# A change to a kernel

A Trainium2 kernel in raw Bass. Each change is traced through the code before it is run; then its result is given, and at the end why.

## The inputs

From the reference program:

~~~python
kernel_name = 'mk_adaln_d1_jaxref_r4_b2df3d'
~~~

The reference program's inputs, by name, type and shape:

~~~text
L0_attn_x: float32 [2, 2048, 256]
L0_attn_Wq: float32 [256, 256]
L0_attn_bq: float32 [256]
L0_attn_Aq: float32 [8, 256]
L0_attn_Bq: float32 [256, 8]
L0_attn_Wk: float32 [256, 256]
L0_attn_bk: float32 [256]
L0_attn_Ak: float32 [8, 256]
L0_attn_Bk: float32 [256, 8]
L0_attn_Wv: float32 [256, 256]
L0_attn_bv: float32 [256]
L0_attn_Av: float32 [8, 256]
L0_attn_Bv: float32 [256, 8]
L0_attn_Wo: float32 [256, 256]
L0_attn_bo: float32 [256]
L0_attn_Ao: float32 [8, 256]
L0_attn_Bo: float32 [256, 8]
L0_ffn_gate_w: float32 [8, 256]
L0_ffn_shared_gate: float32 [512, 256]
L0_ffn_shared_up: float32 [512, 256]
L0_ffn_shared_down: float32 [256, 512]
L0_ffn_r_gate: float32 [8, 512, 256]
L0_ffn_r_up: float32 [8, 512, 256]
L0_ffn_r_down: float32 [8, 256, 512]
L0_c: float32 [2, 256]
L0_wmod: float32 [256, 1536]
~~~

## The kernel

This version passes the check below. Parts that the changes do not touch are left out, as marked.

~~~python
from contextlib import ExitStack
import numpy as np
import concourse.bass as bass
from concourse import mybir
F32 = mybir.dt.float32
BF16 = mybir.dt.bfloat16
U32 = mybir.dt.uint32
ALU = mybir.AluOpType
ACT = mybir.ActivationFunctionType
AX = mybir.AxisListType
P = 128
B, S, D = 2, 2048, 256
H, DH = 16, 16
R = 8
LORA_SCALE = 2.0
F, E = 512, 8
T = B * S
HALF = D // P
FC = F // P
CH = 512
NCH = T // CH
CPB = S // CH
TPC = CH // P
NT = T // P
KT = S // P
NH = B * H
NTILE = NT + E - 1
NSLOT = NTILE * P
ZERO = 3
EPS = 1e-5
AHEAD = 2
HROWS = 4 * DH
LROWS = 2 * DH
# ... lines 34 to 47 stand in the diff
def wait(eng, semaphore, n):
    if not isinstance(n, int) or n > 0:
        eng.wait_ge(semaphore, n)
class Region:
    def __init__(self, nc, start, end):
        self.nc, self.at, self.end = nc, start, end
    def __call__(self, name, shape, dt=F32):
        size = int(np.prod(shape[1:])) * (2 if dt == BF16 else 4)
        t = self.nc.alloc_sbuf_tensor_at(name, shape, dt, offset=self.at)
        self.at += -(-size // 32) * 32
        assert self.at <= self.end, name
        return t
class Steps:
    def __init__(self, eng, sem):
        self.eng, self.sem, self.count, self.loop = eng, sem, 0, None
    def __call__(self, ins):
        ins.then_inc(self.sem, 1)
        self.count += 1
        self.eng.wait_ge(self.sem, self.count if self.loop is None else self.loop + self.count)
    def turns(self, index, per):
        self.loop, self.first = index * per, self.count
# ... lines 69 to 74 stand in the diff
    with ExitStack() as ctx:
        def sem(name):
            return ctx.enter_context(nc.semaphore(name))
        ps = ctx.enter_context(nc.psum_tensor("ps", [P, 8, 512], F32))
        def scratch(name, shape, dt=F32):
            return nc.dram_tensor(name, shape, dt, kind="Internal").ap()
        qk_dram = scratch("qk_parts", (2, 3, B * D, S), BF16)
        o_dram = scratch("head_out", (NH, P, CH))
        rl_dram = scratch("inverse_sums", (NH * CPB, CH))
# ... lines 84 to 86 left out
        xs_dram = scratch("sorted_in", (NSLOT, XW))
        top = nc.sbuf_usable_end // 32 * 32
        queries_at = top - NB * 2 * 2 * HS
        expert_bytes = E * 4 * (2 * HALF * F + FC * D)
        experts_at = top - expert_bytes
        held = Region(nc, -(-nc.sbuf_base // 32) * 32, experts_at)
        ident = held("ident", [P, P])
        eps = held("eps", [P, 1])
        woT = held("woT", [P, HALF, D])
        gateT = held("gateT", [P, HALF, E])
        rowmod = held("rowmod", [P, B, 4, D])
# ... lines 98 to 102 left out
        zero_row = held("zero_row", [P, XW])
        sums = held("sums", [P, CH])
        tags = held("tags", [P, NT + 1, TAGS])
        iotas = held("iotas", [P, E + NT + NTILE])
        stage_at = held.at
        r = Region(nc, stage_at, experts_at)
        v_all = r("v_all", [P, NT, D])
        order = ((NH - 2) % NB, (NH - 3) % NB, (NH - 1) % NB)
        vs = {n: r(f"vs{n}", [P, KT, 32]) for n in order[:2]}
        k_high, k_low = {}, {}
        for n in order:
            k_high[n], k_low[n] = r(f"k_high{n}", [P, S], BF16), r(f"k_low{n}", [P, S], BF16)
        vs[order[2]] = r(f"vs{order[2]}", [P, KT, 32])
        mb = buffers("mb", [KT, 2, P], BF16, r, NB)
# ... lines 117 to 123 stand in the diff
        q_low = buffers("q_low", [P, HS], BF16, r, NB)
        r = Region(nc, experts_at, queries_at)
        cT = r("cT", [P, HALF, B])
        cS = r("cS", [P, HALF, B])
        cB = r("cB", [P, HALF, B, P])
        wmod = r("wmod", [P, HALF, 6 * D])
# ... lines 130 to 136 left out
        gtmp_at = r.at
        x_t = buffers("x_t", [P, TPC, D], F32, r)
        xn = buffers("xn", [P, TPC, D], F32, r)
        hT = buffers("hT", [P, HALF, CH], F32, r)
        qf = buffers("qf", [P, CH], F32, r, UQ)
        parts = buffers("parts", [P, 3, CH], BF16, r, UQ)
# ... lines 143 to 148 stand in the diff
        loA = r("loA", [R, 4, D])
        loB = r("loB", [R, 4, D])
        r = Region(nc, experts_at, top)
        rgT = r("rgT", [P, E, HALF, F])
        ruT = r("ruT", [P, E, HALF, F])
        rdT = r("rdT", [P, E, FC, D])
        late_at = experts_at - 4 * (P + NT * E)
        r = Region(nc, late_at, experts_at)
        before = r("before", [P, P])
        logits = r("logits", [P, NT, E])
        r = Region(nc, stage_at, late_at)
        h2T = r("h2T", [P, HALF, T])
        after_h2T = r.at
        o_in, l_in, x_in = [], [], []
        for u in range(2):
            o_in.append(r(f"o_in{u}", [P, HALF, CH]))
            l_in.append(r(f"l_in{u}", [P, HALF, CH]))
            x_in.append(r(f"x_in{u}", [P, TPC, D]))
        x1 = buffers("x1", [P, TPC, D], F32, r)
        h2 = buffers("h2", [P, TPC, D], F32, r)
        h2Tc = buffers("h2Tc", [P, HALF, CH], F32, r)
# ... lines 170 to 172 left out
        r = Region(nc, after_h2T, late_at)
        sgate = buffers("sgate", [P, CH], F32, r)
# ... lines 175 to 234 left out
        s_v = sem("s_v")
        s_vbank_free = sem("s_vbank_free")
        s_stack = [sem(f"s_stack{p}") for p in range(NB)]
        s_rows = sem("s_rows")
        s_ones = sem("s_ones")
# ... lines 240 to 245 stand in the diff
        s_exp_free = sem("s_exp_free")
        s_prob_free = sem("s_prob_free")
        s_head = sem("s_head")
        s_hstore = sem("s_hstore")
        s_expert = sem("s_expert")
        s_zero = sem("s_zero")
# ... lines 252 to 301 left out
        def hold(eng):
            eng.sem_inc(s_hold, 1)
# ... lines 304 to 307 left out
        rows = lambda dram, t, n: dram[bass.ds(t * P, n * P), :].rearrange("(t p) d -> p t d", p=P)
# ... lines 309 to 311 left out
        def moments(dve, step, g, u, nth):
            dve.wait_ge(s_x[u], 16 * (nth + 1))
# ... lines 314 to 320 left out
        def normalize(dve, step, g, u):
            dve.wait_ge(s_std, g + 1)
            step(dve.reciprocal(std[:], std[:]))
            wait(dve, s_xn_free, g - 1)
# ... lines 325 to 328 left out
        def setup_sync(sp):
            for dst, src in first_loads[:-1]:
                sp.dma_start(dst[:], src).then_inc(s_const, 16)
            sp.dma_start(wT[:], io["wT"]).then_inc(s_wT, 16)
            sp.dma_start(x_t[1][:], rows(io["x"], TPC, TPC)).then_inc(s_x[1], 16)
            dst, src = first_loads[-1]
            sp.dma_start(dst[:], src).then_inc(s_bv, 16)
            sp.wait_ge(s_norm, 1)
            sp.dma_start(x_t[0][:], rows(io["x"], 2 * TPC, TPC)).then_inc(s_x[0], 16)
            sp.dma_start(wmod[:, :, 512:], io["wmod"][:, :, 512:]).then_inc(s_wrow, 16)
        def setup_scalar(act):
            act.dma_start(x_t[0][:], rows(io["x"], 0, TPC)).then_inc(s_x[0], 16)
            act.dma_start(wmod[:, :, 0:512], io["wmod"][:, :, 0:512]).then_inc(s_wmod, 16)
# ... lines 342 to 360 left out
        def setup_vector(dve, step):
            step(dve.memset(eps[:], EPS))
            dve.memset(ones[:], 1.0)
            step(dve.memset(zero_row[:, 0:D], 0.0))
            dve.sem_inc(s_eps, 1)
# ... lines 366 to 368 left out
            dve.tensor_scalar(bqk[:, 0:2], bqk_in[:, 0:2], 0.25, None, ALU.mult)
# ... lines 370 to 372 left out
            for m in range(4):
                dst = wqkv[:, m] if m < 3 else woT[:]
                w = dve.scalar_tensor_tensor(dst.rearrange("p k d -> p (k d)"), ps[:, 4 + m, :], LORA_SCALE,
                                             wT[:, m].rearrange("p k d -> p (k d)"), ALU.mult, ALU.add)
            w.then_inc(s_weff, 1)
            dve.wait_ge(s_mcol, 1)
            step(dve.tensor_copy(colmod[:].rearrange("p v k b -> p (v k b)"), ps[:, 2, 0:2 * HALF * B]))
            dve.tensor_scalar(colmod[:, 1], colmod[:, 1], 1.0, None, ALU.add).then_inc(s_colmod, 1)
            moments(dve, step, 1, 1, 0)
# ... lines 382 to 397 stand in the diff
        def project_sync(sp):
            def load(g, u):
                sp.dma_start(x_t[u][:], rows(io["x"], g * TPC, TPC)).then_inc(s_x[u], 16)
            def store(g, b, j):
                for o in range(UQ):
                    half = o % 2
                    sp.wait_ge(s_qf_free, UQ + UQ * g + o + 1)
                    dst = qk_dram[o // 2].rearrange("s (b c) t -> c s b t", b=B)
                    sp.dma_start(dst[half * P:(half + 1) * P, :, bass.ds(b, 1), bass.ds(j * CH, CH)].squeeze(2),
                                 parts[o][:]).then_inc(s_parts[o], 16)
            with sp.Fori(0, CPB // 2) as i:
# ... lines 409 to 415 left out
            for o in range(UQ):
                sp.wait_ge(s_parts[o], 16 * (CPB + 1))
            sp.wait_ge(s_rows, 1)
            stack(sp, (0, 0))
            store(CPB, 1, 0)
            stack(sp, (0, 1))
            for dst, src in late_loads:
                sp.dma_start(dst[:], src).then_inc(s_late, 16)
            store(CPB + 1, 1, 1)
            stack(sp, (0, 2))
            for dst, name in ((wgT, "wgT"), (wuT, "wuT"), (wdT, "wdT")):
                sp.dma_start(dst[:], io[name]).then_inc(s_shared, 16)
            for g in range(CPB + 2, NCH):
                store(g, 1, g % CPB)
        BESIDE = {CPB: 2, CPB + 1: 8, CPB + 2: 11, CPB + 3: PAIRS - 21}
        def units_beside(g):
            if g not in BESIDE:
                return iter(()), [0] * 7
            first = sum(n for c, n in BESIDE.items() if c < g)
            n = BESIDE[g]
            share = [0, 0, 0, 0, 0, 0, n] if g == CPB else [n * (i + 1) // 7 - n * i // 7 for i in range(7)]
# ... lines 437 to 443 stand in the diff
                for k in range(HALF):
                    for t in range(TPC):
                        mm = pe.transpose(ps[:, k, t * P:(t + 1) * P], xn[u][:, t, k * P:(k + 1) * P], ident[:])
                mm.then_inc(s_xn_free, 1)
            def qk(g, u, o):
# ... lines 449 to 461 left out
            def chunk(g, u):
                static = isinstance(g, int)
                units, share = units_beside(g if static else None)
                def beside(step):
                    for _ in range(share[step]):
                        max_pair(pe, (0, 0), next(units))
# ... lines 468 to 481 left out
        def project_scalar(act):
            act.sem_inc(s_qbank_free, AHEAD)
            for o in range(UQ):
                act.sem_inc(s_parts[o], 16)
            act.wait_ge(s_colmod, 1)
            def modulate(g, u, b):
                act.wait_ge(s_xn_free, g + 1)
                wait(act, s_v, 1 + 2 * (g - 1))
# ... lines 490 to 493 left out
            def take(g, o):
                bank, scale = 2 + o % 2, 0.25 if o < 2 else 1.0
                act.wait_ge(s_unit, UQ * g + o + 1)
                act.wait_ge(s_qf_free, UQ * g + o + 1)
                act.activation(qf[o][:], ps[:, bank, :], ACT.Identity, bias=bqk[:, o:o + 1], scale=scale)
                act.wait_ge(s_parts[o], 16 * (g + 1))
                act.activation(parts[o][:, 0, :], ps[:, bank, :], ACT.Identity, bias=bqk[:, o:o + 1],
                               scale=scale).then_inc(s_qbank_free, 1)
            def middle(g, o):
                act.wait_ge(s_rest, UQ * g + o + 1)
                act.copy(parts[o][:, 1, :], rest[o][:]).then_inc(s_mid, 1)
# ... lines 505 to 517 left out
            modulate(0, 0, 0)
            with act.Fori(0, CPB // 2) as i:
                for u in range(2):
                    chunk(2 * i + u, u, (2 * i + u + 1) // CPB, True, True)
            for g in range(CPB, NCH):
                chunk(g, g % 2, 1, g + 1 < NCH, g + 2 < NCH)
# ... lines 524 to 530 stand in the diff
                                  ps[:, 7, :].rearrange("p (c d) -> p c d", d=D),
                                  bv_row[:].unsqueeze(1).to_broadcast([P, 2, D]), ALU.add).then_inc(s_vbank_free, 1)
            def chunk(g, u, nth, more2):
                units, share = units_beside(g if isinstance(g, int) else None)
# ... lines 535 to 541 stand in the diff
                v(g, 0)
                beside(3)
                if more2:
                    normalize(dve, step, g + 2, u)
                beside(4, 5)
                v(g, 1)
                beside(6)
            with dve.Fori(0, CPB // 2) as i:
# ... lines 550 to 552 left out
            step.close(CPB // 2, 4)
            for g in range(CPB, NCH):
                chunk(g, g % 2, g // 2, g + 2 < NCH)
        def project_gpsimd(pool, step):
            for p in range(NB):
# ... lines 558 to 561 left out
            pool.sem_inc(s_rows, 1)
            pool.sem_inc(s_qf_free, UQ)
            def remainder(g, o):
                pool.wait_ge(s_qbank_free, AHEAD + UQ * g + o + 1)
                pool.tensor_tensor(rest[o][:], qf[o][:], parts[o][:, 0, :], ALU.subtract).then_inc(s_rest, 1)
            def last_part(g, o):
                pool.wait_ge(s_mid, UQ * g + o + 1)
                pool.tensor_tensor(parts[o][:, 2, :], rest[o][:], parts[o][:, 1, :],
                                   ALU.subtract).then_inc(s_qf_free, 1)
# ... lines 571 to 579 left out
        num = lambda h: NB * h[0] + h[1]
        nth = lambda h: h[0] + h[1] // NB
        buf = lambda h: h[1] % NB
        plus = lambda h, k: (h[0], h[1] + k)
        def sum_halves(b):
            n, w = P // 2, CH // 2
            pairs = slice(b * n, (b + 1) * n)
            return [(sums[h * n:(h + 1) * n, b * w:(b + 1) * w], pairs, slice(h * w, (h + 1) * w))
                    for h in range(2)]
        def fetch_sums(sp, b):
            sp.wait_ge(s_hstore, 16 * (H * (b + 1) + 1))
            for dst, pairs, cols in sum_halves(b):
                sp.dma_start(dst, o_dram.rearrange("n (j r) t -> (n j) r t", r=32)[pairs, DH, cols]
                             ).then_inc(s_sums, 16)
        def store_inverse(sp, b):
            sp.wait_ge(s_rl, b + 1)
            for src, pairs, cols in sum_halves(b):
                sp.dma_start(rl_dram[pairs, cols], src).then_inc(s_rlst, 16)
        def invert(dve, b):
            mine = sums[:, b * CH // 2:(b + 1) * CH // 2]
            dve.wait_ge(s_sums, 32 * (b + 1))
            dve.reciprocal(mine, mine).then_inc(s_rl, 1)
        def stack(sp, h):
            p = buf(h)
            mine = bass.ds(num(h) * DH, DH)
            q_parts, k_parts = qk_dram[0], qk_dram[1]
            for u in range(2):
                first, cols = u * HROWS, slice(u * HS, (u + 1) * HS)
                for part in range(2):
                    at = slice(first + part * 2 * DH, first + (part + 1) * 2 * DH)
                    sp.dma_start(q_high[p][at, :], q_parts[0:2, mine, cols]).then_inc(s_stack[p], 16)
                    sp.dma_start(k_high[p][at, :], k_parts[part:part + 1].to_broadcast([2, B * D, S])[:, mine, :]
                                 ).then_inc(s_stack[p], 16)
                for n, (q_part, k_part) in enumerate(((2, 0), (0, 2))):
                    at = slice(first + n * DH, first + (n + 1) * DH)
                    sp.dma_start(q_low[p][at, :], q_parts[q_part, mine, cols]).then_inc(s_stack[p], 16)
                    sp.dma_start(k_low[p][at, :], k_parts[k_part, mine, :]).then_inc(s_stack[p], 16)
# ... lines 617 to 625 stand in the diff
                        sp.dma_start(q_low[p][row:row + 1, :].rearrange("a (t c) -> a t c", t=HT),
                                     mb[p][u * HT:(u + 1) * HT, m, :]).then_inc(s_mrows[p], 16)
            def head_store(h):
                sp.wait_ge(s_head, num(h) + 1)
                sp.dma_start(o_dram[bass.ds(num(h), 1)].squeeze(0), head_out[:]).then_inc(s_hstore, 16)
            def turn(h, last):
                if last >= 2:
                    sp.wait_ge(s_score, 2 * KT * num(h))
# ... lines 634 to 640 stand in the diff
            maxima((0, 0))
            maxima((0, 1))
            for n in range(1, NH):
                turn((0, n), NH - 1 - n)
            sp.wait_ge(s_rlst, 32)
            sp.wait_ge(s_prob_free, AHEAD + KT * (NH - 1))
            merge_load(sp, 0, 0, 0, 0)
# ... lines 648 to 678 stand in the diff
            pe.wait_ge(s_vbank_free, 1 + 2 * NCH)
            def scores(h, kt, i):
                p = buf(h)
                if kt == 0 and i == 0:
                    pe.wait_ge(s_mrows[p], 64 * (nth(h) + 2))
                pe.wait_ge(s_exp_free, 2 * KT * num(h) + 2 * kt + i + 1)
                for n, (keys, queries) in enumerate(((k_high[p], q_high[p]), (k_low[p], q_low[p]))):
                    for u in range(2):
                        mine = slice(u * HROWS, u * HROWS + (LROWS + 2 if n else HROWS))
                        mm = pe.matmul(ps[:, 2 * i + u, :], keys[mine, kt * P:(kt + 1) * P],
                                       queries[mine, i * CH:(i + 1) * CH], start=(n == 0), stop=(n == 1))
                mm.then_inc(s_score, 1)
            def weigh(h, kt):
                if kt == 0:
                    pe.wait_ge(s_vs, num(h) + 1)
                    pe.wait_ge(s_head, num(h))
                pe.wait_ge(s_exp_free, AHEAD + 2 * KT * num(h) + 2 * kt + 2)
                for j in range(CPB):
                    mm = pe.matmul(ps[32 * j:32 * j + 32, 7, :], vs[buf(h)][:, kt, :],
                                   prob[:, kt % 2, j * CH:(j + 1) * CH], start=(kt == 0), stop=(kt == KT - 1))
                mm.then_inc(s_prob_free, 1)
            def turn(h, after):
                for kt in range(1, KT + 1 if after else KT):
                    this = (h, kt) if kt < KT else (plus(h, 1), 0)
                    following = (h, kt + 1) if kt + 1 < KT else (plus(h, 1), kt + 1 - KT)
                    first, who = LEAD + 2 * (kt - 1), plus(h, 1)
                    if first >= PAIRS:
                        first, who = first - PAIRS, plus(h, 2)
                    beside = after >= (1 if who == plus(h, 1) else 2)
# ... lines 708 to 715 stand in the diff
                    if after or kt + 1 < KT:
                        scores(*following, 0)
                if not after:
                    weigh(h, KT - 1)
            pe.wait_ge(s_rows, 1)
# ... lines 721 to 723 left out
            for n in range(2 * B):
                for k in range(HALF):
                    mm = pe.matmul(ps[:, n, :], cB[:, k, n // 2, :],
                                   wmod[:, k, (n % 2 + 1) * 512:(n % 2 + 2) * 512], start=(k == 0), stop=(k == 1))
                mm.then_inc(s_mrow, 1)
                for m in range(n * LEAD // 4, (n + 1) * LEAD // 4):
                    if m:
                        max_pair(pe, (0, 1), m)
            pe.wait_ge(s_mod, 4)
            scores((0, 0), 0, 0)
            scores((0, 0), 0, 1)
# ... lines 735 to 772 stand in the diff
            act.sem_inc(s_hstore, 16)
            def exps(n, kt):
                act.wait_ge(s_prob_free, KT * n + kt + 1)
                for half in range(2):
                    act.wait_ge(s_score, 2 * KT * n + 2 * kt + half + 1)
                    act.activation(prob[:, kt % 2, :].rearrange("p (u c n) -> p u c n", u=2, c=2)[:, :, half, :],
                                   ps[:, 2 * half:2 * half + 2, :], ACT.Exp).then_inc(s_exp_free, 1)
            def head_copy(n):
# ... lines 781 to 795 stand in the diff
            pool.tensor_copy(zero_row[:, D:XW], tags[:, NT, :]).then_inc(s_ones, 1)
            pool.wait_ge(s_ones, 1)
            pool.wait_ge(s_vbank_free, 1 + 2 * NCH)
            def stage(h):
# ... lines 800 to 828 stand in the diff
            for k in range(HALF):
                heads = o_dram[bass.ds(b * H + k * (H // HALF), H // HALF)]
                rows_of = heads[:, bass.ds(32 * j, 32), :]
                sp.dma_start(o_in[u][:, k, :], rows_of[:, 0:DH, :]).then_inc(s_oin[u], 16)
                inv = rl_dram.rearrange("(n j) t -> n j t", j=CPB)[bass.ds(b * H + k * (H // HALF), H // HALF)]
                sp.dma_start(l_in[u][:, k, :], inv[:, bass.ds(j, 1), :].to_broadcast(
                    [H // HALF, DH, CH])).then_inc(s_oin[u], 16)
        def merge_load_x(sp, g, u):
            sp.dma_start(x_in[u][:], rows(io["x"], g * TPC, TPC)).then_inc(s_xin[u], 16)
        def merge_sync(sp):
            load = lambda *chunk: merge_load(sp, *chunk)
            def following(g, u, b, j):
                sp.wait_ge(s_op, g + 1)
                load(g + 2, u, b, j)
                sp.wait_ge(s_x1, g + 1)
                merge_load_x(sp, g + 2, u)
                store(g, u)
            def store(g, u):
                sp.wait_ge(s_x1, g + 1)
                sp.dma_start(rows(x1_dram, g * TPC, TPC), x1[u][:]).then_inc(s_x1st[u], 16)
            sp.wait_ge(s_head, NH)
# ... lines 850 to 853 left out
            sp.dma_start(before[:], io["before"]).then_inc(s_before, 16)
# ... lines 855 to 860 left out
            with sp.Fori(1, NCH // 2 - 1) as i:
                for u in range(2):
                    following(2 * i + u, u, (i + 1) // 2, (i + 1) % 2 * 2 + u)
            store(NCH - 2, 0)
            store(NCH - 1, 1)
        GATE_BANK = (4, 0)
        DOWN_BANK = (6, 2)
        RANK_BANK = 6
        def gate_up(pe, g, fc):
            bank = GATE_BANK[fc % 2]
            pe.wait_ge(s_gu_free, FC * g + fc + 1)
            for w, at in ((wgT, bank), (wuT, bank + 1)):
                for k in range(HALF):
                    mm = pe.matmul(ps[:, at, :], w[:, k, fc * P:(fc + 1) * P],
                                   h2T[:, k, bass.ds(g * CH, CH)], start=(k == 0), stop=(k == 1))
            mm.then_inc(s_gu, 1)
        def route_ranks(pe):
            pe.wait_ge(s_before, 16)
            pe.wait_ge(s_oh, 1)
            for k, counted in enumerate((before, ones)):
                mm = pe.matmul(ps[:, RANK_BANK, k * NT * E:(k + 1) * NT * E], counted[:],
                               onehot[:].rearrange("p t e -> p (t e)"), start=True, stop=True)
            mm.then_inc(s_rank, 1)
        OUT_BANK = (0, 5)
# ... lines 885 to 891 stand in the diff
                for t in range(TPC):
                    for k in range(HALF):
                        mm = pe.matmul(ps[:, OUT_BANK[u] + t // 2, t % 2 * D:(t % 2 + 1) * D],
                                       o_in[u][:, k, t * P:(t + 1) * P],
                                       woT[:, k, :], start=(k == 0), stop=(k == 1))
                mm.then_inc(s_op, 1)
            def turn(g, u):
                pe.wait_ge(s_h2, g + 1)
                pe.wait_ge(s_h2T, g + 1)
                for k in range(HALF):
                    for t in range(TPC):
                        mm = pe.transpose(ps[:, 2 + k, t * P:(t + 1) * P], h2[u][:, t, k * P:(k + 1) * P], ident[:])
                mm.then_inc(s_h2_free, 1)
            def route_logits(g, u):
                pe.wait_ge(s_h2T, g + 2)
                pe.wait_ge(s_lg, g + 1)
                for t in range(TPC):
                    for k in range(HALF):
                        mm = pe.matmul(ps[:, 7, t * E:(t + 1) * E], h2Tc[u][:, k, t * P:(t + 1) * P],
# ... lines 911 to 925 left out
            pe.sem_inc(s_gu_free, AHEAD)
# ... lines 927 to 936 left out
        def merge_vector(dve, step):
            def divide(g, u, nth):
                dve.wait_ge(s_oin[u], 64 * (nth + 1))
                dve.tensor_tensor(o_in[u][:], o_in[u][:], l_in[u][:], ALU.mult).then_inc(s_on, 1)
            def residual(g, u, nth, b):
                dve.wait_ge(s_op, g + 1)
                dve.wait_ge(s_x1st[u], 16 * (nth + 1))
# ... lines 944 to 947 left out
                dve.tensor_tensor(x1[u][:], x1[u][:], x_in[u][:], ALU.add).then_inc(s_x1, 1)
# ... lines 949 to 956 left out
            def normalize2(g, u, nth):
                dve.wait_ge(s_std2, g + 1)
                step(dve.reciprocal(std2[:], std2[:]))
                wait(dve, s_h2_free, g - 1)
                dve.wait_ge(s_h2st[u], 16 * (nth + 1))
# ... lines 962 to 965 left out
            for u in range(2):
                dve.sem_inc(s_x1st[u], 16)
                dve.sem_inc(s_h2st[u], 16)
# ... lines 969 to 971 left out
            dve.wait_ge(s_hstore, 16 * (NH + 1))
# ... lines 973 to 988 left out
        def merge_gpsimd(pool, step):
            def bias(g, u, nth, b):
                pool.wait_ge(s_xin[u], 16 * (nth + 1))
                hold(pool)
                pool.tensor_tensor(x_in[u][:], x_in[u][:], gbo[:, bass.ds(b, 1), :].to_broadcast([P, TPC, D]),
                                   ALU.add).then_inc(s_xb, 1)
            def modulate(g, u, b):
# ... lines 996 to 1000 left out
                pool.tensor_tensor(h2[u][:], h2[u][:], rowmod[:, bass.ds(b, 1), 1, :].to_broadcast(
                    [P, TPC, D]), ALU.add).then_inc(s_h2, 1)
# ... lines 1003 to 1013 left out
        def merge_scalar(act):
            act.sem_inc(s_h2T, 1)
            act.sem_inc(s_lg, 1)
# ... lines 1017 to 1019 left out
            def take(g, u):
                act.wait_ge(s_h2, g + 1)
                act.dma_start(rows(h2_dram, g * TPC, TPC), h2[u][:]).then_inc(s_h2st[u], 16)
# ... lines 1023 to 1027 left out
            def take_logits(g):
                act.wait_ge(s_lgp, g + 1)
                act.copy(logits[:, bass.ds(TPC * g, TPC), :].rearrange("p t e -> p (t e)"),
                         ps[:, 7, 0:TPC * E]).then_inc(s_lg, 1)
# ... lines 1032 to 1052 left out
        def shared_hidden(dve, g, u, fc):
            dve.wait_ge(s_silu, FC * g + fc + 1)
            if fc == 0:
                wait(dve, s_y, g - 1)
            dve.tensor_tensor(hid[u][:, fc, :], sgate[fc % 2][:], ps[:, GATE_BANK[fc % 2] + 1, :],
                              ALU.mult).then_inc(s_gu_free, 1)
        def route_vector(dve, step):
# ... lines 1060 to 1085 left out
            need, p, q, at = (segs[:, k, :] for k in range(4))
# ... lines 1087 to 1104 left out
            dve.tensor_scalar(tile_e[:], tile_f[:], float(E - 1), None, ALU.min).then_inc(s_route, 1)
# ... lines 1106 to 1108 left out
        def shared_sync(sp):
# ... lines 1110 to 1113 left out
            def load(g, u):
                sp.dma_start(xr[u][:], rows(x1_dram, g * TPC, TPC)).then_inc(s_xr[u], 16)
            def token_rows(i, u):
                wait(sp, s_scat[u], 16 * i)
                sp.dma_start(sc_x[u][:, 0:D], h2_dram[bass.ds((NSC * i + u) * P, P), :]).then_inc(s_scx[u], 16)
# ... lines 1119 to 1122 left out
            def store(g, u):
                sp.wait_ge(s_x2, g + 2)
                sp.dma_start(rows(x2_dram, g * TPC, TPC), xr[u][:]).then_inc(s_x2st[u], 16)
# ... lines 1126 to 1140 left out
        def scatter_gpsimd(pool, step):
            pool.wait_ge(s_route, 1)
            pool.wait_ge(s_sig, 1)
            pool.wait_ge(s_zero, 16 * (NTILE // ZERO + 1))
# ... lines 1145 to 1157 left out
        def shared_tensor(pe):
            def down(g, u):
                pe.wait_ge(s_gu_free, AHEAD + FC * (g + 1))
# ... lines 1161 to 1188 left out
        def shared_vector(dve, step):
# ... lines 1190 to 1192 left out
            def residual(g, u, nth, b):
# ... lines 1194 to 1197 left out
                dve.wait_ge(s_xr[u], 16 * (nth + 1))
                dve.tensor_tensor(xr[u][:], xr[u][:], ymod[:], ALU.add).then_inc(s_x2, 1)
                dve.wait_ge(s_x2, g + 2)
            dve.sem_inc(s_x2, 1)
# ... lines 1202 to 1216 left out
        def turns(eng, turn, lead, step=None):
# ... lines 1218 to 1232 left out
        def routed_load(sp, k):
            u = tbuf(k)
            wait(sp, s_xs_free, tnum(k) - NX + 1)
            wait(sp, s_sel, tnum(k) - NX + 1)
            sp.dma_start(xs[u][:], xs_dram[bass.ds(tnum(k) * P, P), :]).then_inc(s_xs[u], 16)
# ... lines 1238 to 1245 left out
        def routed_tensor(pe):
            pe.wait_ge(s_expert, 48 * E)
            def turn_in(k):
                pe.wait_ge(s_xsc, tnum(k) + 1)
                wait(pe, s_xsT, tnum(k))
# ... lines 1251 to 1261 left out
            def turn_hidden(k):
                u = pair(k)
                pe.wait_ge(s_ehid, tnum(k) + 1)
                wait(pe, s_ehT, tnum(k))
# ... lines 1266 to 1268 left out
            def down(k):
# ... lines 1270 to 1272 left out
                wait(pe, s_eout, tnum(k) - 1)
# ... lines 1274 to 1279 left out
            def turn(k):
                this, next1, next2 = (later(k, n) for n in range(3))
                if next1:
                    e = expert_of(next1)
                    pe.wait_ge(s_xsT, tnum(next1) + 1)
                    wait(pe, s_esig, tnum(next1) - 1)
# ... lines 1286 to 1288 left out
                if next1:
                    wait(pe, s_ehid, tnum(next1) - 1)
# ... lines 1291 to 1296 left out
        def routed_scalar(act):
            def silu(k):
                u = pair(k)
                act.wait_ge(s_egate, tnum(k) + 1)
                wait(act, s_ehid, tnum(k) - 1)
                act.activation(esig[u][:], ps[:, egate_bank(k), :], ACT.Silu).then_inc(s_esig, 1)
            def take(k):
                u = pair(k)
                act.wait_ge(s_ehTp, tnum(k) + 1)
                wait(act, s_ey, tnum(k) - 1)
                act.copy(ehT[u][:].rearrange("p c n -> p (c n)"), ps[:, 5, :]).then_inc(s_ehT, 1)
# ... lines 1308 to 1313 left out
        def routed_vector(dve, step, last_residual):
            def weigh_rows(k):
                u = tbuf(k)
                dve.wait_ge(s_xs[u], 16 * (tnth(k) + 1))
                dve.tensor_scalar(xs[u][:, 0:D], xs[u][:, 0:D], xs[u][:, D:D + 1], None,
                                  ALU.mult).then_inc(s_xsc, 1)
            def rows_in(k):
                dve.wait_ge(s_xs_free, tnum(k) + 1)
                wait(dve, s_eup, tnum(k) - 1)
                dve.tensor_copy(xsT[pair(k)][:].rearrange("p c n -> p (c n)"), ps[:, 0, 0:D]).then_inc(s_xsT, 1)
            def hidden(k):
# ... lines 1325 to 1327 left out
                wait(dve, s_ehTp, tnum(k) - 1)
                dve.tensor_tensor(ehid[u][:], esig[u][:], ps[:, eup_bank(k), :], ALU.mult).then_inc(s_ehid, 1)
            def select(k):
                u, flag = pair(k), xs[tbuf(k)][:, D + 2:D + 4]
                wait(dve, s_eout, tnum(k) - 1)
                step(dve.tensor_scalar(gsel[u][:], rowmod[:, 0, 3, :], flag[:, 0:1], None, ALU.mult))
                dve.scalar_tensor_tensor(gsel[u][:], rowmod[:, 1, 3, :], flag[:, 1:2], gsel[u][:], ALU.mult,
                                         ALU.add).then_inc(s_sel, 1)
            def index(k):
                u = tbuf(k)
                wait(dve, s_ost[u], 16 * tnth(k))
                dve.tensor_copy(cix[u][:], xs[u][:, D + 1:D + 2]).then_inc(s_ix, 1)
            def take(k):
# ... lines 1341 to 1343 left out
                dve.tensor_tensor(eout[tbuf(k)][:], ps[:, 6 + pair(k), 0:D], gsel[pair(k)][:],
                                  ALU.mult).then_inc(s_eout, 1)
            def finish(k):
# ... lines 1347 to 1349 left out
                dve.tensor_tensor(eout[u][:], eout[u][:], x2_in[u][:], ALU.add).then_inc(s_out, 1)
# ... lines 1351 to 1367 left out
        def routed_gpsimd(pool):
            for u in range(2):
                pool.wait_ge(s_x2st[u], 16 * NCH // 2)
            def gather(k):
                u = tbuf(k)
                pool.wait_ge(s_ix, tnum(k) + 1)
                wait(pool, s_out, tnum(k) - NX + 1)
# ... lines 1375 to 1377 left out
            def scatter(k):
                u = tbuf(k)
                before_k = (k[0], k[1] - 1)
                wait(pool, s_ost[tbuf(before_k)], 16 * (tnth(before_k) + 1))
# ... lines 1382 to 1434 left out
def laid_out(a):
# ... lines 1436 to 1440 left out
    at = lambda n: a["L0_attn_" + n]
# ... lines 1442 to 1466 left out
def kernel(**inputs):
# ... lines 1468 to 1470 left out
    arrays, io = {}, {}
    for name, a in laid_out({k: np.asarray(v) for k, v in inputs.items()}).items():
        a = np.ascontiguousarray(a)
        arrays["in_" + name] = a
        io[name] = nc.dram_tensor("in_" + name, a.shape, mybir.dt.from_np(a.dtype), kind="ExternalInput").ap()
# ... lines 1476 to 1479 left out
~~~

## The check

Each version is built for the chip and then run in the instruction-level simulator with its race detector on. The run must end, and the outputs must be finite and agree with the reference within bounds. A version can fail by a data race, a semaphore race, a deadlock, NaN or inf, wrong values, a read of memory that it has not written, or a refusal by the build. The simulator fills memory that was never written with NaN and refuses most reads of bytes that still belong to an earlier tile.

## Change 1, to the kernel above

~~~diff
--- before.py
+++ after.py
@@ -34,14 +34,15 @@
 HT = KT // 2
 HS = S // 2
 PAIRS = HT * CPB
-LEAD = 10
+LEAD = 12
 UNITS = 2 * PAIRS
 STACK = 16 * 16
 UQ = 2 * D // P
 TAGS = 4
 XW = D + TAGS
-MAXIMA = UNITS + 1
 RING = 3
+TURN_AT = 2
+FOLDS = 4
 NSC = 4
 NX = 4
 NB = 3
@@ -69,6 +70,33 @@
     def close(self, trips, per):
         assert self.count == self.first + per, (self.count, self.first, per)
         self.count, self.loop = self.first + trips * per, None
+class Ring:
+    def __init__(self):
+        self.place, self.released = {}, []
+        count = {"dve": 0, "act": 0}
+        for n in range(NH + 1):
+            for m in range(PAIRS if n < NH else 0):
+                for u in range(2):
+                    self.add((n, m, u), "act" if copied(n, m) and u else "dve", count)
+                if n and m == TURN_AT:
+                    self.add((n - 1, "turned"), "dve", count)
+        self.add((NH - 1, "turned"), "dve", count)
+        self.total = count
+    def add(self, what, engine, count):
+        self.place[what] = len(self.released)
+        count[engine] += 1
+        self.released.append((engine, count[engine]))
+    def bank(self, what):
+        return 4 + self.place[what] % RING
+    def made(self, what):
+        return self.place[what] + 1
+    def taken(self, what):
+        return self.released[self.place[what]][1]
+def copied(n, m):
+    return n > 0 and (m % CPB == 1 or m == TURN_AT + 1)
+COPIED = [m for m in range(PAIRS) if copied(1, m)]
+def fold_number(n, m):
+    return (n - 1) * len(COPIED) + COPIED.index(m)
 def buffers(name, shape, dt, region, n=2):
     return [region(f"{name}{i}", shape, dt) for i in range(n)]
 def block_kernel(nc, io, out):
@@ -117,7 +145,7 @@
         head_out = r("head_out_sb", [P, CH])
         prob_at = r.at
         prob = r("prob", [P, 2, S])
-        mx = r("mx", [P, KT, CPB])
+        mx = buffers("mx", [P, KT, CPB], F32, r)
         mneg = r("mneg", [P, KT])
         r = Region(nc, queries_at, top)
         q_high = buffers("q_high", [P, HS], BF16, r, NB)
@@ -143,6 +171,8 @@
         stats = r("stats", [P, TPC, 6])
         mv = r("mv", [P, TPC, 2])
         std = r("std", [P, TPC])
+        r = Region(nc, r.at, queries_at)
+        taken = buffers("taken", [P, CH], F32, r, FOLDS)
         gtmp = Region(nc, gtmp_at, queries_at)("gtmp", [P, 2, B, 2, D])
         r = Region(nc, prob_at, experts_at)
         rest = buffers("rest", [P, CH], F32, r, UQ)
@@ -240,6 +270,8 @@
         s_vs = sem("s_vs")
         s_max = sem("s_max")
         s_ring = sem("s_ring")
+        s_copied = sem("s_copied")
+        s_fold = sem("s_fold")
         s_neg = sem("s_neg")
         s_mrows = [sem(f"s_mrows{p}") for p in range(NB)]
         s_score = sem("s_score")
@@ -382,16 +414,17 @@
             normalize(dve, step, 1, 1)
             dve.wait_ge(s_csilu, 1)
             dve.tensor_copy(cB[:], cS[:].unsqueeze(3).to_broadcast([P, HALF, B, P])).then_inc(s_crow, 1)
-        def gates(pool, step):
+        def scale_modulation(pool, step):
             pool.wait_ge(s_mod, 4)
             step(pool.tensor_scalar(rowmod[:, :, 2, :], rowmod[:, :, 2, :], 1.0, None, ALU.add))
-            for v in (0, 3):
-                g, mag, sign = rowmod[:, :, v, :], gtmp[:, 0, :, v // 3, :], gtmp[:, 1, :, v // 3, :]
-                step(pool.tensor_scalar(sign, g, 0.0, 2.0, ALU.is_ge, ALU.mult))
-                step(pool.tensor_scalar(sign, sign, -1.0, None, ALU.add))
-                step(pool.tensor_tensor(mag, sign, g, ALU.mult))
-                step(pool.tensor_scalar(mag, mag, 0.25, None, ALU.max))
-                step(pool.tensor_tensor(g, sign, mag, ALU.mult))
+        def gate(pool, step, v):
+            g, mag, sign = rowmod[:, :, v, :], gtmp[:, 0, :, v // 3, :], gtmp[:, 1, :, v // 3, :]
+            step(pool.tensor_scalar(sign, g, 0.0, 2.0, ALU.is_ge, ALU.mult))
+            step(pool.tensor_scalar(sign, sign, -1.0, None, ALU.add))
+            step(pool.tensor_tensor(mag, sign, g, ALU.mult))
+            step(pool.tensor_scalar(mag, mag, 0.25, None, ALU.max))
+            step(pool.tensor_tensor(g, sign, mag, ALU.mult))
+        def gate_bias(pool):
             pool.tensor_tensor(gbo[:], rowmod[:, :, 0, :], bo_row[:].unsqueeze(1).to_broadcast([P, B, D]),
                                ALU.mult).then_inc(s_gates, 1)
             pool.wait_ge(s_gates, 1)
@@ -437,7 +470,6 @@
             return iter(range(first, first + n)), share
         def project_tensor(pe):
             pe.sem_inc(s_v, 1)
-            pe.sem_inc(s_max, 1)
             def turn(g, u):
                 pe.wait_ge(s_norm, g + 1)
                 wait(pe, s_hT, g)
@@ -524,7 +556,6 @@
         def project_vector(dve, step):
             dve.sem_inc(s_vbank_free, 1)
             dve.wait_ge(s_bv, 16)
-            dve.sem_inc(s_ring, 1)
             def v(g, half):
                 dve.wait_ge(s_v, 2 * g + half + 2)
                 dve.tensor_tensor(v_all[:, bass.ds(TPC * g + 2 * half, 2), :],
@@ -535,7 +566,7 @@
                 def beside(*steps):
                     for s in steps:
                         for _ in range(share[s]):
-                            reduce_pair(dve, step, (0, 0), next(units))
+                            reduce_pair(dve, (0, 0), next(units))
                 if more2:
                     moments(dve, step, g + 2, u, nth + 1)
                 beside(0, 1, 2)
@@ -617,9 +648,9 @@
         def attend_sync(sp):
             for o in range(UQ):
                 sp.wait_ge(s_parts[o], 16 * (NCH + 1))
-            def maxima(h, last=False):
+            def maxima(h):
                 p = buf(h)
-                sp.wait_ge(s_ring, MAXIMA * (num(h) + 1) + (1 if last else 2))
+                sp.wait_ge(s_ring, ring.taken((num(h), "turned")))
                 for u in range(2):
                     for m in range(2):
                         row = u * HROWS + LROWS + m
@@ -634,7 +665,7 @@
                     stack(sp, plus(h, 2))
                 head_store(plus(h, -1))
                 if last >= 1:
-                    maxima(plus(h, 1), last == 1)
+                    maxima(plus(h, 1))
                 if last == 1:
                     fetch_sums(sp, 0)
                     store_inverse(sp, 0)
@@ -648,31 +679,26 @@
             merge_load_x(sp, 0, 0)
             merge_load(sp, 1, 1, 0, 1)
             head_store((0, NH - 1))
-        item = lambda k: k + (k > 0)
-        first_head = lambda h: isinstance(h[0], int) and num(h) == 0
-        ring_bank = lambda k: 4 + item(k) % RING
-        TURNED_BANK = 4 + 1
+        ring = Ring()
+        def ring_place(pe, what):
+            at = ring.place[what]
+            if at >= RING:
+                engine, n = ring.released[at - RING]
+                pe.wait_ge(s_ring if engine == "dve" else s_copied, n)
+            return ps[:, ring.bank(what), :]
         def max_pair(pe, h, m):
-            p, t, c = buf(h), m // CPB, m % CPB
-            def unit(u):
+            p, n, t, c = buf(h), num(h), m // CPB, m % CPB
+            if m == 0:
+                pe.wait_ge(s_stack[p], STACK * (nth(h) + 1))
+            banks = [ring_place(pe, (n, m, u)) for u in range(2)]
+            for u in range(2):
                 mine = slice(u * HROWS, (u + 1) * HROWS)
-                pe.matmul(ps[:, ring_bank(2 * m + u), :], q_high[p][mine, t * P:(t + 1) * P],
+                pe.matmul(banks[u], q_high[p][mine, t * P:(t + 1) * P],
                           k_high[p][mine, c * CH:(c + 1) * CH], start=True, stop=True).then_inc(s_max, 1)
-            if m:
-                pe.wait_ge(s_ring, MAXIMA * num(h) + item(2 * m + 1) - RING + 1)
-                unit(0)
-                unit(1)
-                return
-            pe.wait_ge(s_stack[p], STACK * (nth(h) + 1))
-            if not first_head(h):
-                pe.wait_ge(s_ring, MAXIMA * num(h) - 1)
-            unit(0)
-            if not first_head(h):
-                turn_maxima(pe, plus(h, -1))
-            unit(1)
         def turn_maxima(pe, h):
+            bank = ring_place(pe, (num(h), "turned"))
             pe.wait_ge(s_neg, num(h) + 1)
-            pe.transpose(ps[0:KT, TURNED_BANK, 0:P], mneg[:, :], ident[:]).then_inc(s_max, 1)
+            pe.transpose(bank[0:KT, 0:P], mneg[:, :], ident[:]).then_inc(s_max, 1)
         def attend_tensor(pe):
             pe.sem_inc(s_prob_free, AHEAD)
             pe.wait_ge(s_qbank_free, AHEAD + UQ * NCH)
@@ -708,8 +734,8 @@
                     scores(*this, 1)
                     if beside:
                         max_pair(pe, who, first)
-                    elif first == 0 and after == 1:
-                        turn_maxima(pe, plus(h, 1))
+                    if first == TURN_AT and num(who) > 1 and num(who) <= NH:
+                        turn_maxima(pe, plus(who, -1))
                     weigh(h, kt - 1)
                     if beside:
                         max_pair(pe, who, first + 1)
@@ -735,38 +761,38 @@
             scores((0, 0), 1, 0)
             for n in range(NH):
                 turn((0, n), min(NH - 1 - n, 2))
-        def reduce_pair(dve, step, h, m):
-            t, c = m // CPB, m % CPB
-            for u in range(2):
-                k = 2 * m + u
-                if k == 1 and not first_head(h):
-                    turned_maxima(dve, step, plus(h, -1))
-                dve.wait_ge(s_max, 2 if first_head(h) and k == 0 else MAXIMA * num(h) + item(k) + 1)
+        def reduce_pair(dve, h, m):
+            n, t, c = num(h), m // CPB, m % CPB
+            for u in range(1 if copied(n, m) else 2):
+                what = (n, m, u)
                 at = u * HT + t
-                dve.tensor_reduce(mx[:, at, c:c + 1], ps[:, ring_bank(k), :], AX.X, ALU.max).then_inc(s_ring, 1)
-        def turned_maxima(dve, step, h, last=False):
-            dve.wait_ge(s_max, MAXIMA * (num(h) + 1) + (1 if last else 2))
+                dve.wait_ge(s_max, ring.made(what))
+                dve.tensor_reduce(mx[n % 2][:, at, c:c + 1], ps[:, ring.bank(what), :], AX.X,
+                                  ALU.max).then_inc(s_ring, 1)
+        def turned_maxima(dve, step, h):
+            what = (num(h), "turned")
+            dve.wait_ge(s_max, ring.made(what))
             dve.wait_ge(s_mrows[buf(h)], 64 * (nth(h) + 1))
-            turned = ps[0:KT, TURNED_BANK, 0:P]
+            turned = ps[0:KT, ring.bank(what), 0:P]
             step(dve.tensor_copy(mb[buf(h)][:, 0, :], turned))
             dve.tensor_tensor(mb[buf(h)][:, 1, :], turned, mb[buf(h)][:, 0, :],
                               ALU.subtract).then_inc(s_ring, 1)
         def attend_vector(dve, step):
-            def head(h, pairs=range(1, PAIRS), last=False):
-                for m in pairs:
-                    reduce_pair(dve, step, h, m)
-                dve.wait_ge(s_ring, MAXIMA * (num(h) + 1))
-                dve.tensor_reduce(mneg[:], mx[:], AX.X, ALU.max, negate=True).then_inc(s_neg, 1)
-                if last:
-                    turned_maxima(dve, step, h, last)
-                else:
-                    dve.wait_ge(s_neg, num(h) + 1)
-                    reduce_pair(dve, step, plus(h, 1), 0)
+            def negate(n):
+                dve.wait_ge(s_ring, ring.taken((n, PAIRS - 1, 0 if copied(n, PAIRS - 1) else 1)))
+                wait(dve, s_fold, n * len(COPIED))
+                dve.tensor_reduce(mneg[:], mx[n % 2][:], AX.X, ALU.max, negate=True).then_inc(s_neg, 1)
             for p in range(NB):
                 dve.sem_inc(s_mrows[p], 64)
-            head((0, 0), pairs=())
             for n in range(1, NH):
-                head((0, n), last=n == NH - 1)
+                for m in range(PAIRS):
+                    reduce_pair(dve, (0, n), m)
+                    if m == 0:
+                        negate(n - 1)
+                    if m == TURN_AT:
+                        turned_maxima(dve, step, (0, n - 1))
+            negate(NH - 1)
+            turned_maxima(dve, step, (0, NH - 1))
             invert(dve, 0)
         def attend_scalar(act):
             act.sem_inc(s_exp_free, AHEAD)
@@ -781,15 +807,28 @@
                 act.wait_ge(s_prob_free, AHEAD + KT * (n + 1))
                 act.wait_ge(s_hstore, 16 * (n + 1))
                 act.copy(head_out[:], ps[:, 7, :]).then_inc(s_head, 1)
+            def take_maxima(n, m):
+                if n >= NH or not copied(n, m):
+                    return
+                k = fold_number(n, m)
+                wait(act, s_fold, k - FOLDS + 1)
+                act.wait_ge(s_max, ring.made((n, m, 1)))
+                act.copy(taken[k % FOLDS][:], ps[:, ring.bank((n, m, 1)), :]).then_inc(s_copied, 1)
             for c in range(4):
                 act.wait_ge(s_mrow, c + 1)
                 act.copy(rowmod[:].rearrange("p b v d -> p (b v d)")[:, c * 512:(c + 1) * 512],
                          ps[:, c, :]).then_inc(s_mod, 1)
+                for m in range(c * LEAD // 4, (c + 1) * LEAD // 4):
+                    take_maxima(1, m)
             for n in range(NH):
                 for kt in range(KT):
                     exps(n, kt)
                     if n and kt == 0:
                         head_copy(n - 1)
+                    before_now = PAIRS * (n + 1) + LEAD + 2 * (kt - 1)
+                    if n or kt:
+                        for ahead in range(2):
+                            take_maxima((before_now + ahead) // PAIRS, (before_now + ahead) % PAIRS)
             head_copy(NH - 1)
         def attend_gpsimd(pool, step):
             pool.wait_ge(s_late, 16 * len(late_loads))
@@ -800,29 +839,57 @@
                 n = num(h)
                 pool.tensor_copy(vs[buf(h)][:, :, 0:DH],
                                  v_all[:, bass.ds(n // H * KT, KT), bass.ds(n % H * DH, DH)]).then_inc(s_vs, 1)
+            padded = xs_dram.rearrange("(n p) d -> p n d", p=P)
+            def zero(piece):
+                pool.dma_start(padded[:, bass.ds(piece * ZERO, ZERO), :],
+                               zero_row[:].unsqueeze(1).to_broadcast([P, ZERO, XW])).then_inc(s_zero, 16)
+            def fold(n, m):
+                k = fold_number(n, m)
+                rows, t, c = taken[k % FOLDS], HT + m // CPB, m % CPB
+                pool.wait_ge(s_copied, k + 1)
+                w = CH // 2
+                while w > 1:
+                    step(pool.tensor_tensor(rows[:, 0:w], rows[:, 0:w], rows[:, w:2 * w], ALU.max))
+                    w //= 2
+                wait(pool, s_neg, n - 1)
+                pool.tensor_tensor(mx[n % 2][:, t, c:c + 1], rows[:, 0:1], rows[:, 1:2], ALU.max).then_inc(s_fold, 1)
+            def following(n):
+                pool.wait_ge(s_prob_free, AHEAD + KT * (n - 1))
+                stage((0, n + 1))
+                i, u = divmod(n + 1 - NB, NB)
+                if i < E and u < 2:
+                    dst, name = ((rgT, "rgT"), (ruT, "ruT"))[u]
+                    pool.dma_start(dst[:, bass.ds(i, 1)], io[name][:, bass.ds(i, 1)]).then_inc(s_expert, 16)
+                elif i < E:
+                    zero(i)
+                else:
+                    zero(n + 1 - NB * (E + 1) + E)
             for n in range(NB):
                 stage((0, n))
             for o in range(UQ):
                 pool.wait_ge(s_parts[o], 16 * (NCH + 1))
-            gates(pool, step)
-            padded = xs_dram.rearrange("(n p) d -> p n d", p=P)
-            def zero(piece):
-                pool.dma_start(padded[:, bass.ds(piece * ZERO, ZERO), :],
-                               zero_row[:].unsqueeze(1).to_broadcast([P, ZERO, XW])).then_inc(s_zero, 16)
             pool.dma_start(x2_dram[T:T + P, :], zero_row[:, 0:D]).then_inc(s_zero, 16)
-            with pool.Fori(0, E) as i:
-                for u in range(NB):
-                    pool.wait_ge(s_prob_free, AHEAD + KT * (NB * i + u + 1))
-                    stage((i, NB + u))
-                    if u < 2:
-                        dst, name = ((rgT, "rgT"), (ruT, "ruT"))[u]
-                        pool.dma_start(dst[:, bass.ds(i, 1)], io[name][:, bass.ds(i, 1)]).then_inc(s_expert, 16)
-                zero(i)
-            for n in range(NB * (E + 1), NH):
-                pool.wait_ge(s_prob_free, AHEAD + KT * (n - NB + 1))
-                stage((0, n))
-                zero(n - NB * (E + 1) + E)
+            for m in COPIED:
+                fold(1, m)
+                if m == COPIED[4]:
+                    scale_modulation(pool, step)
+                if m == COPIED[5]:
+                    gate(pool, step, 0)
+                if m == COPIED[7]:
+                    gate(pool, step, 3)
+            for m in COPIED:
+                fold(2, m)
+                if m == COPIED[0]:
+                    gate_bias(pool)
+                if m == COPIED[3]:
+                    following(2)
+            for n in range(3, NH):
+                for m in COPIED:
+                    fold(n, m)
+                    if m == COPIED[3] and n + 1 < NH:
+                        following(n)
             pool.wait_ge(s_exp_free, AHEAD + 2 * KT * NH)
+            pool.wait_ge(s_fold, (NH - 1) * len(COPIED))
             for e in range(E):
                 pool.dma_start(rdT[:, e:e + 1], io["rdT"][:, e:e + 1]).then_inc(s_expert, 16)
         def merge_load(sp, g, u, b, j):
@@ -885,7 +952,8 @@
         def merge_tensor(pe):
             pe.wait_ge(s_late, 16 * len(late_loads))
             pe.wait_ge(s_exp_free, AHEAD + 2 * KT * NH)
-            pe.wait_ge(s_ring, MAXIMA * NH + 1)
+            pe.wait_ge(s_ring, ring.total["dve"])
+            pe.wait_ge(s_copied, ring.total["act"])
             def out_proj(g, u):
                 pe.wait_ge(s_on, g + 1)
                 wait(pe, s_x1, g - 1)
~~~

### Trace

1. Hunks in order.
- LEAD 10→12; MAXIMA goes; TURN_AT=2, FOLDS=4 are new.
- Class Ring gives every PSUM ring item a place, a bank 4+place%3, a `made` count on s_max and a `taken` count on s_ring or s_copied.
- mx becomes two buffers; four `taken` buffers go in after std.
- s_copied and s_fold are new.
- gates is split into three functions.
- The initial `pe.sem_inc(s_max, 1)` and `dve.sem_inc(s_ring, 1)` go.
- maxima on SP waits on ring.taken.
- max_pair and turn_maxima use ring_place; turn calls turn_maxima at first == TURN_AT.
- reduce_pair, turned_maxima and attend_vector are rewritten.
- ACT gets take_maxima; Pool gets fold and following.
- merge_tensor waits on both ring totals.

2. Ring places. Head 0 has 32 pairs of 2, places 0..63, all released by DVE. Head 1: m=0 takes 64,65; m=1 takes 66,67; m=2 takes 68,69; (0,"turned") takes 70; m=3 takes 71,72; m=4 takes 73,74. copied(1,m) holds for m = 1,3,5,9,13,17,21,25,29, nine items, so 67 and 72 are released by ACT. With `made` = place+1 and no initial increment on s_max, the count is right only if PE issues every item in that order.

3. Does PE issue them in order in the steady loop? first = 12+2(kt-1). At kt=10 it is 30, at kt=11 it wraps to 0 with who = h+2, at kt=12 it is 2. max_pair(who,2) is followed by turn_maxima(who-1), then weigh, then max_pair(who,3). That matches the place order for who = 2..31. For n=30, after=1, kt=12 gives who=32 with beside false, and `num(who) <= NH` lets turn_maxima(31) through. For n=31, who=33 is excluded. So this loop emits turned 1..31 and never turned 0: head (0,0) starts with who = 1 at first=12, and its first==2 belongs to who=2.

4. Who emits (0,"turned")? Head 1's pairs 1..11 come from the prologue, `for m in range(n * LEAD // 4, (n + 1) * LEAD // 4): if m: max_pair(pe, (0, 1), m)`. The loop is unchanged and has no turn_maxima at m==2. Before, the transpose of head 0 came from inside max_pair at m==0 (`turn_maxima(pe, plus(h, -1))`), and that branch is removed. The new max_pair contains no transpose.

5. Could the left-out lines 721-723 hold it? They are common to both versions. In the old one, a turn_maxima for head 0 there would have been a second increment of s_max beside the one within max_pair, breaking `MAXIMA * num(h) + item(k) + 1` counting (65 per head: 64 units and one transpose). Pair (0,1),0 must come there since the loop skips m=0. The passing counts leave no room for a separate transpose. The item at place 70 is therefore never issued.

6. Effect at head 1. After m=2, s_max = 70. PE goes to m=3: place 71 needs released[68] and place 72 needs released[69], both DVE. s_max becomes 71, then 72. DVE in turned_maxima(0) waits for made = 71 and is satisfied by the matmul of (1,3,0). It reads bank 4+70%3 = 5, where place 67, the product of (1,1,1), lies. The rows mb[0] become raw scores instead of negated maxima. It then releases place 70, so PE's place 73 may proceed. Head 0 gets a wrong shift.

7. Does anything stop at once? From here each `made` count is met by the increment of the following item. Item p needs s_max p+1, given by PE's place p+1. PE issues the next pair after released[p-2] and released[p-1], neither of which is p. Example: ACT's copy of place 72 needs 73, given by (1,4,0), which waits on 70 and 71. Place 75 waits on 72, by then available. No stop in the middle.

8. ACT against PE in attention: exps(n,kt) comes before take_maxima for that step. The late increment comes from PE's step kt+1, whose scores(this,1) needs exps of kt only, already done. turn_maxima(1) needs s_neg 2. negate(1) follows reduce_pair of (2,0), whose second item needs (2,1)'s first increment; PE issues that before the transpose. This holds too.

9. The last item. Total places are 32*64+32 = 2080. PE makes 2048 matmul increments and 31 transposes, 2079. DVE's final `turned_maxima(dve, step, (0, NH - 1))` waits `ring.made` = 2080. PE has no further increment in the code, so this wait cannot be met, and the stop comes one item earlier: DVE's reduction of (31,31,1) needs s_max 2079, PE has made 2078 before the transpose of head 31, and that transpose waits for s_neg 32, which negate(31) gives only after that reduction. s_ring does not reach taken((31,"turned")); SP's maxima(31) stays; s_mrows for head 31 is never raised, and the merge after it cannot start.

10. Other places, briefly. taken[k%4]: ACT waits s_fold k-3 before reusing a slot, and Pool's fold waits s_copied k+1; closed. Pool reads only SBUF, never the ring bank, as the Trainium skill page on PSUM requires. mx[n%2] fold waits s_neg n-1, so negate(n-2) has read it; DVE's own reduction comes after its own negate in queue order, and the s_ring handshakes separate them widely. mx column widths agree: [P,KT,CPB] with at = HT+t for u=1.

11. Expert loads: following runs for n=2..30, stages heads 3..31. i,u from n-2: 24 rg/ru loads for i<8,u<2 count 16, plus rdT 8, total 24 = 48*8/16; zero pieces 0..7 (u=2), then for n+1=27..31 pieces 8..12. NTILE = 39, ZERO = 3 gives 13 pieces plus the x2 row, 14; agrees. The two DMA families are complete. The bytes of the `taken` region (8 KiB) cannot be totalled since lines are left out.

12. Weighing. The missing head-0 transpose gives wrong maxima early, but the comparison of outputs needs a run that ends. The s_max deficit of one leaves DVE waiting for ever on every schedule. Neither fault depends on timing, and every early-satisfied wait but the missing transpose's own is only delayed, so a race report is less likely. The forecast is a deadlock.

Verdict before the run: it deadlocks (chance of passing: 4 in 100).

### Result

The version was refused by the build.

~~~text
AssertionError: tensor_tensor on nc.gpsimd: max with in0 dt.float32, in1 dt.float32 and out dt.float32 has no Pool-engine datapath: with a floating-point out the Pool engine runs only pow, or add, subtract and mult on floating-point inputs (neuron-cc: NCC_IBIR766 "the Pool engine only supports pow/add/subtract/mult for float TensorTensor", or NCC_IXCG966 / NCC_IXCG083 when in0 is a 32- or 64-bit integer); use nc.vector.tensor_tensor
  line 1495, in block_kernel: @block.gpsimd
  line 1499, in _: attend_gpsimd(pool, step)
  line 873, in attend_gpsimd: fold(1, m)
  line 852, in fold: step(pool.tensor_tensor(rows[:, 0:w], rows[:, 0:w], rows[:, w:2 * w], ALU.max))
~~~

## Why change 1 failed

Another version passed the same check. Against the failing version (the hunks that bear on the fault; 2 others are left out):

~~~diff
--- before.py
+++ after.py
@@ -42,7 +42,9 @@
 XW = D + TAGS
 RING = 3
 TURN_AT = 2
-FOLDS = 4
+FOLDS = 3
+FOLDED = 64
+COPIED = (3, 7, 13, 17, 23, 27)
 NSC = 4
 NX = 4
 NB = 3
@@ -173,6 +174,7 @@
         std = r("std", [P, TPC])
         r = Region(nc, r.at, queries_at)
         taken = buffers("taken", [P, CH], F32, r, FOLDS)
+        folded = buffers("folded", [P, len(COPIED) // 2, 2, FOLDED], F32, r)
         gtmp = Region(nc, gtmp_at, queries_at)("gtmp", [P, 2, B, 2, D])
         r = Region(nc, prob_at, experts_at)
         rest = buffers("rest", [P, CH], F32, r, UQ)
@@ -272,6 +274,7 @@
         s_ring = sem("s_ring")
         s_copied = sem("s_copied")
         s_fold = sem("s_fold")
+        s_unfold = sem("s_unfold")
         s_neg = sem("s_neg")
         s_mrows = [sem(f"s_mrows{p}") for p in range(NB)]
         s_score = sem("s_score")
@@ -734,7 +737,7 @@
                     scores(*this, 1)
                     if beside:
                         max_pair(pe, who, first)
-                    if first == TURN_AT and num(who) > 1 and num(who) <= NH:
+                    if first == TURN_AT and num(who) <= NH:
                         turn_maxima(pe, plus(who, -1))
                     weigh(h, kt - 1)
                     if beside:
@@ -755,6 +758,8 @@
                 for m in range(n * LEAD // 4, (n + 1) * LEAD // 4):
                     if m:
                         max_pair(pe, (0, 1), m)
+                    if m == TURN_AT:
+                        turn_maxima(pe, (0, 0))
             pe.wait_ge(s_mod, 4)
             scores((0, 0), 0, 0)
             scores((0, 0), 0, 1)
@@ -779,8 +784,13 @@
                               ALU.subtract).then_inc(s_ring, 1)
         def attend_vector(dve, step):
             def negate(n):
+                if n:
+                    dve.wait_ge(s_fold, n * len(COPIED))
+                    rows = mx[n % 2][:].rearrange("p t c -> p (t c)")[:, UNITS // 2:UNITS // 2 + 30]
+                    dve.tensor_reduce(rows.rearrange("p (i k) -> p i k", k=10)[:, :, 3:8:4], folded[n % 2][:], AX.X,
+                                      ALU.max).then_inc(s_unfold, 1)
+                    dve.wait_ge(s_unfold, n)
                 dve.wait_ge(s_ring, ring.taken((n, PAIRS - 1, 0 if copied(n, PAIRS - 1) else 1)))
-                wait(dve, s_fold, n * len(COPIED))
                 dve.tensor_reduce(mneg[:], mx[n % 2][:], AX.X, ALU.max, negate=True).then_inc(s_neg, 1)
             for p in range(NB):
                 dve.sem_inc(s_mrows[p], 64)
@@ -845,14 +855,18 @@
                                zero_row[:].unsqueeze(1).to_broadcast([P, ZERO, XW])).then_inc(s_zero, 16)
             def fold(n, m):
                 k = fold_number(n, m)
-                rows, t, c = taken[k % FOLDS], HT + m // CPB, m % CPB
+                rows, j = taken[k % FOLDS], COPIED.index(m)
                 pool.wait_ge(s_copied, k + 1)
                 w = CH // 2
-                while w > 1:
-                    step(pool.tensor_tensor(rows[:, 0:w], rows[:, 0:w], rows[:, w:2 * w], ALU.max))
+                while w >= FOLDED:
+                    a, b = rows[:, 0:w], rows[:, w:2 * w]
+                    step(pool.tensor_tensor(a, a, b, ALU.subtract))
+                    step(pool.tensor_scalar(a, a, 3.0e38, 0.0, ALU.min, ALU.max))
+                    if w > FOLDED:
+                        step(pool.tensor_tensor(a, a, b, ALU.add))
                     w //= 2
-                wait(pool, s_neg, n - 1)
-                pool.tensor_tensor(mx[n % 2][:, t, c:c + 1], rows[:, 0:1], rows[:, 1:2], ALU.max).then_inc(s_fold, 1)
+                wait(pool, s_unfold, n - 2)
+                pool.tensor_tensor(folded[n % 2][:, j // 2, j % 2, :], a, b, ALU.add).then_inc(s_fold, 1)
             def following(n):
                 pool.wait_ge(s_prob_free, AHEAD + KT * (n - 1))
                 stage((0, n + 1))
~~~

The build stops at the first Pool fold. With `w = CH // 2` = 256, `fold` emits `step(pool.tensor_tensor(rows[:, 0:w], rows[:, 0:w], rows[:, w:2 * w], ALU.max))` on float32 buffers. The deciding rule comes from the message: with a floating-point output, a Pool `tensor_tensor` runs only pow, or add, subtract and mult on floating-point inputs. The GPSIMD skill page names max as slower there. The closing instruction of `fold`, which writes `mx` with `ALU.max`, breaks the same rule.

The repair cures it. Each halving of the columns becomes `ALU.subtract`, then a `tensor_scalar` with `ALU.min, ALU.max`, then `ALU.add`: max(a−b, 0)+b, up to rounding. `tensor_scalar` with max was already legal on Pool in the kernel's gate code. The halving runs for w = 256, 128 and 64. The 64 remaining columns go to `folded`, and Vector's `tensor_reduce` in `negate` finishes them into `mx`, with `s_unfold` ordering the reuse of `folded`.

On a chip. The build refuses this version, so no program exists and nothing reaches a chip.

The trace in hindsight. Step 10 failed. It cleared `fold` with "Pool reads only SBUF", checking memory access and slot counts but never the operation `ALU.max` for that instruction form on that engine. The printed Pool `tensor_tensor` calls that passed use only subtract, mult and add; max appears on Pool only in `tensor_scalar`. That contrast should have raised the question, though the ban itself is in the builder's rules.

Steps 3 to 6 hold: nothing in this version issues head 0's transpose. The passing version adds `if m == TURN_AT: turn_maxima(pe, (0, 0))` to the prologue, so it lacks that fault. Step 9's counts recount correctly, 2080 places against 2079 increments, but the deadlock was not run; the build refused first. Step 12 ranked only runtime faults and so missed that a build refusal precedes them. It also played down a race too easily: the missing place 70 was the one that would wait for ACT's release of place 67 in bank 5, and PE's place 73 waits only for DVE's release of place 70, so no printed wait keeps PE from overwriting bank 5 while ACT still copies place 67. Step 11's "24 rg/ru loads" is misworded: there are 16, plus 8 of `rdT`, 24 in all.

To carry over. When a change moves elementwise work to the Pool engine, check each ALU operation against what that instruction form allows there for its dtypes; max being accepted in Pool `tensor_scalar` says nothing about Pool `tensor_tensor`.
